# A change to a kernel

A Trainium2 kernel in Tile for eight cores. Each change is traced through the code before it is run; then its result is given, and at the end why.

## The inputs

From the reference program:

~~~python
kernel_name = 'mk_xattn_ffn_d1_seqx_r8_d2ed59'
~~~

The reference program's inputs, by name, type and shape, before any split over the cores:

~~~text
x: bfloat16 [8, 128, 256]
ctx_2048: bfloat16 [8, 128, 256]
L0_xattn_Wq: bfloat16 [256, 256]
L0_xattn_Wk: bfloat16 [64, 256]
L0_xattn_Wv: bfloat16 [64, 256]
L0_xattn_Wfc: bfloat16 [256, 256]
L0_xattn_bfc: bfloat16 [256]
L0_ffn_Wr: bfloat16 [64, 256]
L0_ffn_router_bias: bfloat16 [64]
L0_ffn_affinity: bfloat16 [64, 4]
L0_ffn_te_W1: bfloat16 [128, 256]
L0_ffn_te_b1: bfloat16 [128]
L0_ffn_te_W2: bfloat16 [4, 128]
L0_ffn_te_b2: bfloat16 [4]
L0_ffn_Wg: bfloat16 [64, 256, 64]
L0_ffn_Wu: bfloat16 [64, 256, 64]
L0_ffn_Wd: bfloat16 [64, 64, 256]
L0_ffn_Sg: bfloat16 [2, 256, 256]
L0_ffn_Su: bfloat16 [2, 256, 256]
L0_ffn_Sd: bfloat16 [2, 256, 256]
~~~

## The kernel

This version passes the check below.

~~~python
import concourse.bass as bass
import concourse.tile as tile
from concourse import mybir
from concourse.kernels.custom_comms.operand import DstId, remote_transfer
from concourse.libnrt import PhysicalAddress, get_dma_mask_from_physical, logical_to_physical_core_id
from concourse.masks import make_identity
F32 = mybir.dt.float32
BF = mybir.dt.bfloat16
ACT = mybir.ActivationFunctionType
OP = mybir.AluOpType
AX = mybir.AxisListType
def input_shard_spec():
    return {
        "x": (("core_a", "core_b", "hbm"), None, None),
        "ctx_2048": (("core_a", "core_b", "hbm"), None, None),
    }
def route(arm):
    there = logical_to_physical_core_id(arm.logical - arm.logical % 8, arm.node_id_4, trn_type="TRN2")
    return arm.pa, PhysicalAddress.from_phys(there), get_dma_mask_from_physical(arm.pa.phys, there)
def kernel(tc, ins, outs):
    nc = tc.nc
    out = outs[0]
    T, D, E, F = 128, 256, 64, 64
    SC = 1.0 / (8.0 ** 0.5)
    I = {k.replace("L0_xattn_", "").replace("L0_ffn_", ""): v for k, v in ins.items()}
    with tc.sbuf_pool(name="w", bufs=1) as wp, tc.sbuf_pool(name="s", bufs=1) as sp, \
            tc.sbuf_pool(name="r", bufs=3) as rp, \
            tc.manual_schedule(engines={mybir.EngineType.Activation, mybir.EngineType.PE, mybir.EngineType.DVE}):
        small = [sp]
        def S(shape, dt=BF, name=None):
            return small[0].tile(shape, dt, name=name)
        front = tc.psum_pool(name="front", bufs=2)
        pool = [front.__enter__()]
        exact_now = [False]
        BANKS = {"sc": 2, "big": 2}
        BUFS = {"warm": 1, "pv": 1, "big": 3}
        def PS(tag="t", dt=F32):
            n = BANKS.get(tag, 1) * 2048 // mybir.dt.size(dt)
            return pool[0].tile([128, n], dt, name=tag, tag=tag, bufs=BUFS.get(tag, 2))
        wm = PS("warm")
        junk = S([128, 512], BF, "junk")
        nc.vector.memset(junk[:], 0.0)
        def warm(n, cols=256):
            for _ in range(0 if exact_now[0] else n):
                nc.tensor.matmul(wm[:, 0:cols], lhsT=junk[:, 0:128], rhs=junk[:, 0:cols], start=True, stop=True)
        ident = S([128, 128], BF, "ident")
        make_identity(nc, ident[:])
        xp = S([T, D + 2], BF, "x_sb")
        x = xp[:, 0:D]
        ctx = S([T, D], BF, "ctx_sb")
        Wq = S([128, 2, D], BF, "Wq_sb")
        Wk = S([128, D], BF, "Wk_sb")
        Wv = S([64, D], BF, "Wv_sb")
        Wfc = S([128, 2, D], BF, "Wfc_sb")
        Wr = S([64, D], BF, "Wr_sb")
        W1 = S([128, D], BF, "W1_sb")
        W2 = S([4, 128], BF, "W2_sb")
        b1 = S([128, 1], BF, "b1_sb")
        b2 = S([128, 4], BF, "b2_sb")
        rb = S([128, 64], BF, "rb_sb")
        aff = S([128, 64, 4], BF, "aff_sb")
        bfp = S([128, D + 2], BF, "bfc_sb")
        bfc = bfp[:, 0:D]
        nc.sync.dma_start(out=x, in_=I["x"][0])
        nc.scalar.dma_start(out=ctx[:], in_=I["ctx_2048"][0])
        nc.scalar.preload_act_table_set("natural_log_exp_and_others")
        nc.sync.dma_start(out=Wq[:], in_=I["Wq"][:, :].rearrange("(c p) d -> p c d", p=128))
        nc.sync.dma_start(out=Wk[:], in_=I["Wk"][:, :].unsqueeze(0).to_broadcast([2, 64, D]))
        nc.gpsimd.dma_start(out=Wv[:], in_=I["Wv"][:, :])
        nc.sync.dma_start(out=Wfc[:], in_=I["Wfc"][:, :].rearrange("(c p) d -> p c d", p=128))
        nc.gpsimd.dma_start(out=bfc, in_=I["bfc"][:].partition_broadcast(128))
        nc.sync.dma_start(out=Wr[:], in_=I["Wr"][:, :])
        nc.sync.dma_start(out=W1[:], in_=I["te_W1"][:, :])
        nc.gpsimd.dma_start(out=W2[:], in_=I["te_W2"][:, :])
        nc.gpsimd.dma_start(out=b1[:], in_=I["te_b1"][:].unsqueeze(1))
        nc.gpsimd.dma_start(out=b2[:], in_=I["te_b2"][:].partition_broadcast(128))
        nc.gpsimd.dma_start(out=rb[:], in_=I["router_bias"][:].partition_broadcast(128))
        nc.gpsimd.dma_start(out=aff[:], in_=I["affinity"][:, :].partition_broadcast(128))
        Sg = wp.tile([128, 4, 256], BF, name="Sg")
        Su = wp.tile([128, 4, 256], BF, name="Su")
        Sd = wp.tile([128, 4, 256], BF, name="Sd")
        nc.sync.dma_start(out=Sg[:], in_=I["Sg"][:, :, :].rearrange("r (p k) h -> (r p) k h", k=4))
        nc.sync.dma_start(out=Su[:], in_=I["Su"][:, :, :].rearrange("r (p k) h -> (r p) k h", k=4))
        Wg, Wu, Wd = [], [], []
        NQ = 4
        n = 32 // NQ
        def load_gu(src, c, name):
            t = wp.tile([128, n, 4, 64], BF, name=f"{name}{c}")
            v = src[:, :, :].rearrange("(r i) (p k) f -> r p i (k f)", r=2, k=4)
            for r in range(2):
                nc.sync.dma_start(out=t[64 * r:64 * r + 64].rearrange("p i k f -> p i (k f)"),
                                  in_=v[r, :, c * n:(c + 1) * n])
            return t
        def load_d(c):
            t = wp.tile([128, 2, n // 2, 256], BF, name=f"Wd{c}")
            v = I["Wd"][:, :, :].rearrange("(r j two) f d -> (two f) r j d", r=2, two=2)
            for r in range(2):
                nc.sync.dma_start(out=t[:, r], in_=v[:, r, c * n // 2:(c + 1) * n // 2])
            return t
        for c in range(NQ):
            Wg.append(load_gu(I["Wg"], c, "Wg"))
            Wu.append(load_gu(I["Wu"], c, "Wu"))
        nc.sync.dma_start(out=Sd[:], in_=I["Sd"][:, :, :].rearrange("i (b p) d -> p (i b) d", p=128))
        for c in range(NQ):
            Wd.append(load_d(c))
        eps = S([128, 1], F32, "eps")
        nc.vector.memset(eps[:], 1e-5)
        csh = S([128, 1], F32, "csh")
        nc.vector.memset(csh[:], -16.0)
        ones = S([128, 128], BF, "ones")
        nc.vector.memset(ones[:], 1.0 / 128)
        avg = S([128, 1], BF, "avg")
        nc.vector.memset(avg[:], 1.0 / 256)
        nc.vector.memset(xp[:, D:D + 1], 0.0)
        nc.vector.memset(bfp[:, D:D + 1], 0.0)
        gmask = S([128, 4], F32, "gmask")
        idv = ident[:].rearrange("p (a g d) -> p g a d", a=4, g=4)
        W1p = S([128, 4, 64], BF, "W1p")
        nc.gpsimd.tensor_copy(out=W1p[:], in_=W1[:].rearrange("h (p k) -> h k p", k=4))
        Wrp = S([64, 4, 64], BF, "Wrp")
        nc.gpsimd.tensor_copy(out=Wrp[:], in_=Wr[:].rearrange("h (p k) -> h k p", k=4))
        va = S([128, 8, 9], BF, "va")
        nc.vector.memset(va[:, :, 8:9], 1.0)
        def tposes(pieces, tag="t", dt=BF):
            ps = PS(tag, dt)
            o = 0
            for a in pieces:
                P, M = a.shape
                nc.tensor.transpose(ps[0:M, o:o + P], a, ident[0:P, 0:P])
                o += P
            return ps
        st = S([128, 6], F32, "st1")
        mv = S([128, 2], F32, "mv1")
        rs1 = S([128, 1], F32, "rs1")
        xn = S([T, D], BF, "xn")
        nc.vector.bn_stats(out=st[:], in_=x)
        nc.vector.bn_aggr(out=mv[:], in_=st[:])
        nc.scalar.activation(out=rs1[:], in_=mv[:, 1:2], func=ACT.Ln, bias=eps[:])
        nc.scalar.activation(out=rs1[:], in_=rs1[:], func=ACT.Exp, scale=-0.5)
        nc.vector.tensor_reduce(out=gmask[:], in_=idv, axis=AX.XY, op=OP.add)
        nc.vector.tensor_scalar(out=xn[:], in0=x, scalar1=mv[:, 0:1], scalar2=rs1[:],
                                op0=OP.subtract, op1=OP.mult)
        warm(5, 512)
        ctxT = S([128, 2, 128], BF, "ctxT")
        ps = tposes([ctx[:, 0:128], ctx[:, 128:256]])
        nc.scalar.copy(out=ctxT[:], in_=ps[:, 0:256].rearrange("p (a b) -> p a b", a=2))
        warm(1, 192)
        WqT0 = S([128, 2, 128], BF, "WqT0")
        WqT1 = S([128, 2, 128], BF, "WqT1")
        WqT = [WqT0, WqT1]
        for k in range(2):
            ps = tposes([Wq[:, c, k * 128:(k + 1) * 128] for c in range(2)], "t" if k else "pv")
            psv = ps[:, 0:256].rearrange("p (g jl jh d) -> p jh jl g d", g=8, jl=2, jh=2)
            for jh in range(2):
                eng = nc.scalar.copy if k else nc.vector.tensor_copy
                eng(out=WqT[k][:, jh, :].rearrange("p (jl g d) -> p jl g d", jl=2, g=8), in_=psv[:, jh])
        WkT = S([128, 2, 128], BF, "WkT")
        ps = tposes([Wk[:, 0:128], Wk[:, 128:256]], "sc", BF)
        nc.vector.tensor_copy(out=WkT[:], in_=ps[:, 0:256].rearrange("p (a b) -> p a b", a=2))
        warm(1, 64)
        xnT = S([128, 2, 128], BF, "xnT")
        ps = tposes([xn[:, 0:128], xn[:, 128:256]], "sc", BF)
        nc.vector.tensor_copy(out=xnT[:], in_=ps[:, 0:256].rearrange("p (a b) -> p a b", a=2))
        warm(1, 192)
        kp1 = PS("sc")
        kp0 = PS("pv")
        for kp in (kp1, kp0):
            for k in range(2):
                nc.tensor.matmul(kp[:, 0:128], lhsT=WkT[:, k, :], rhs=ctxT[:, k, :], start=(k == 0), stop=(k == 1))
        kT0 = S([128, 2, 128], BF, "kT0")
        kT1 = S([128, 2, 128], BF, "kT1")
        kTm = [kT0, kT1]
        nc.vector.tensor_tensor(out=kT0[:], in0=kp0[:, 0:128].unsqueeze(1).to_broadcast([128, 2, 128]),
                                in1=gmask[:, 0:2].unsqueeze(2).to_broadcast([128, 2, 128]), op=OP.mult)
        for b in range(2):
            nc.scalar.activation(out=kT1[:, b, :], in_=kp1[:, 0:128], func=ACT.Copy, scale=gmask[:, 2 + b:3 + b])
        qT = S([128, 2, 128], BF, "qT")
        for jh in range(2):
            qps = PS()
            for k in range(2):
                nc.tensor.matmul(qps[:, 0:128], lhsT=WqT[k][:, jh, :], rhs=xnT[:, k, :], start=(k == 0), stop=(k == 1))
            (nc.vector.tensor_copy if jh else nc.scalar.copy)(out=qT[:, jh], in_=qps[:, 0:128])
        mb = S([128, 1], F32, "mb")
        nmx = S([128, 1], F32, "nmx")
        nc.vector.reduce_sum(out=mb[:], in_=bfc, axis=AX.X)
        nc.vector.scalar_tensor_tensor(out=nmx[:], in0=mb[:], scalar=-1.0 / 256, in1=mv[:, 0:1], op0=OP.mult,
                                       op1=OP.subtract)
        WvT = S([128, 2, 64], BF, "WvT")
        WfcT = S([128, 2, 258], BF, "WfcT")
        wsum = S([128, 2], F32, "wsum")
        Wr2 = S([128, 2, 64], BF, "Wr2")
        Wr4 = S([64, 4, 64], BF, "Wr4")
        W1T = S([128, 2, 128], BF, "W1T")
        W2T = S([128, 4], F32, "W2T")
        b1f = S([128, 1], F32, "b1f")
        nc.gpsimd.tensor_copy(out=b1f[:], in_=b1[:])
        affh = S([128, 64, 4], F32, "affh")
        nc.gpsimd.tensor_scalar(out=affh[:], in0=aff[:], scalar1=0.5, scalar2=None, op0=OP.mult)
        y = S([128, 256], BF, "y")
        every = S([128, 8, 256], BF, "every")
        nc.gpsimd.memset(every[:], 0.0)
        bad = S([1, 1], mybir.dt.int32, "bad")
        fronts = [front]
        def run(exact):
            exact_now[0] = exact
            PT = S([128, 2, 2, 2, 2, 2, 128], BF, "PT")
            def block_keys(Q, gh, gl, jl):
                rows = slice(64 * jl + 32 * Q, 64 * jl + 32 * Q + 32)
                kz = rp.tile([128, 128], BF, name="kz")
                nc.vector.memset(kz[:], 0.0)
                nc.vector.tensor_copy(out=kz[rows], in_=kTm[gh][rows, gl, :])
                return kz
            order = [(Q, gh, gl, jl, jh) for Q in range(2) for gh in range(2) for gl in range(2) for jl in range(2)
                     for jh in range(2)]
            nmT = None
            def negated_max():
                nm = S([128, 128], BF, "nm")
                nc.vector.memset(nm[:], 0.0)
                for Q in range(2):
                    for gh in range(2):
                        sps = PS("sc")
                        for gl in range(2):
                            for jl in range(2):
                                kz = block_keys(Q, gh, gl, jl)
                                for jh in range(2):
                                    o = (gl * 4 + jl * 2 + jh) * 128
                                    nc.tensor.matmul(sps[:, o:o + 128], lhsT=qT[:, jh, :], rhs=kz[:], start=True, stop=True)
                        c = (Q * 2 + gh) * 8
                        nc.vector.tensor_reduce(out=nm[:, c:c + 8], in_=sps[:].rearrange("p (h k) -> p h k", k=128),
                                                axis=AX.X, op=OP.max, negate=True)
                t = S([128, 128], BF, "nmT")
                ps = tposes([nm[:]])
                nc.vector.tensor_copy(out=t[:], in_=ps[:, 0:128])
                return t
            def scores_exact(Q, gh):
                sps = PS("sc")
                for gl in range(2):
                    for jl in range(2):
                        kz = block_keys(Q, gh, gl, jl)
                        for jh in range(2):
                            o = jl * 512 + gl * 256 + jh * 128
                            c = order.index((Q, gh, gl, jl, jh))
                            nc.tensor.matmul(sps[:, o:o + 128], lhsT=kz[:], rhs=qT[:, jh, :], start=True, stop=False)
                            nc.tensor.matmul(sps[:, o:o + 128], lhsT=ident[:, c:c + 1].to_broadcast([128, 128]), rhs=nmT[:],
                                             start=False, stop=True)
                nc.scalar.activation(out=PT[:, Q, gh].rearrange("p a b c q -> p (a b c q)"), in_=sps[:],
                                     func=ACT.Exp, scale=SC)
            def scores(Q, gh):
                if exact:
                    return scores_exact(Q, gh)
                sps = PS("sc")
                for gl in range(2):
                    for jl in range(2):
                        rows = slice(64 * jl + 32 * Q, 64 * jl + 32 * Q + 32)
                        nc.tensor.matmul(sps[:, jl * 512 + gl * 256:jl * 512 + gl * 256 + 256],
                                         lhsT=kTm[gh][rows, gl, :], rhs=qT[rows].rearrange("p a b -> p (a b)"),
                                         start=True, stop=True, tile_position=(64 * jl + 32 * Q, 0))
                nc.scalar.activation(out=PT[:, Q, gh].rearrange("p a b c q -> p (a b c q)"), in_=sps[:],
                                     func=ACT.Exp, scale=SC, bias=csh[:])
            pv = PS("pv")[:, 0:288]
            def weighted_values(Q, gh):
                for jl in range(2):
                    for gl in range(2):
                        for jh in range(2):
                            g = 4 * Q + 2 * gh + gl
                            h = 4 * g + 2 * jl + jh
                            nc.tensor.matmul(pv[:, h * 9:(h + 1) * 9], lhsT=PT[:, Q, gh, jl, gl, jh, :], rhs=va[:, g, :],
                                             start=True, stop=True)
            ao = S([128, 32, 8], BF, "ao")
            rden = S([128, 32], F32, "rden")
            aoT0 = S([128, 128], BF, "aoT0")
            aoT1 = S([128, 128], BF, "aoT1")
            aoT = [aoT0, aoT1]
            def normalise(h0, n):
                pvv = pv.rearrange("p (h c) -> p h c", c=9)[:, h0:h0 + n]
                nc.vector.reciprocal(out=rden[:, h0:h0 + n], in_=pvv[:, :, 8])
                nc.vector.tensor_tensor(out=ao[:, h0:h0 + n], in0=pvv[:, :, 0:8],
                                        in1=rden[:, h0:h0 + n].unsqueeze(2).to_broadcast([128, n, 8]), op=OP.mult)
            def check():
                lo = S([128, 32], F32, "lo")
                cnt = S([128, 32], BF, "cnt")
                nc.gpsimd.tensor_scalar(out=lo[:], in0=rden[:], scalar1=1e-30, scalar2=None, op0=OP.is_ge)
                nc.gpsimd.tensor_scalar(out=cnt[:], in0=rden[:], scalar1=1e30, scalar2=None, op0=OP.is_le)
                nc.gpsimd.tensor_tensor(out=cnt[:], in0=cnt[:], in1=lo[:], op=OP.mult)
                return cnt
            def flip(Q):
                ps = tposes([ao[:, 16 * Q:16 * Q + 16].rearrange("p h d -> p (h d)")])
                nc.vector.tensor_copy(out=aoT[Q][:], in_=ps[:, 0:128])
            if exact:
                nc.scalar.preload_act_table_set("natural_log_exp_and_others")
                nmT = negated_max()
            warm(1, 512)
            scores(0, 0)
            if not exact:
                ps = tposes([Wv[:, 0:128], Wv[:, 128:256]])
                nc.vector.tensor_copy(out=WvT[:], in_=ps[:, 0:128].rearrange("p (a b) -> p a b", a=2))
            scores(0, 1)
            if not exact:
                warm(1, 512)
                vps = PS()[:, 0:64]
                for k in range(2):
                    nc.tensor.matmul(vps, lhsT=ctxT[:, k, :], rhs=WvT[:, k, :], start=(k == 0), stop=(k == 1))
                nc.vector.tensor_copy(out=va[:, :, 0:8], in_=vps.rearrange("p (g d) -> p g d", d=8))
                ps = tposes([Wfc[:, c, k * 128:(k + 1) * 128] for k in range(2) for c in range(2)])
                wps = PS()[:, 0:2]
                for k in range(2):
                    for c in range(2):
                        nc.tensor.matmul(wps[:, k:k + 1], lhsT=Wfc[:, c, k * 128:(k + 1) * 128], rhs=avg[:],
                                         start=(c == 0), stop=(c == 1))
                psv = ps[:, 0:512].rearrange("p (k o) -> p k o", k=2)
                nc.vector.tensor_copy(out=wsum[:], in_=wps)
                for k in range(2):
                    nc.vector.tensor_scalar(out=WfcT[:, k, 0:256], in0=psv[:, k], scalar1=wsum[:, k:k + 1], scalar2=None,
                                            op0=OP.subtract)
                nc.vector.tensor_copy(out=WfcT[:, :, 256:257], in_=wsum[:].unsqueeze(2))
            scores(1, 0)
            weighted_values(0, 0)
            warm(1, 512)
            scores(1, 1)
            weighted_values(0, 1)
            normalise(0, 16)
            if not exact:
                ps = tposes([W1p[:, 2 * k:2 * k + 2, :].rearrange("h k p -> h (k p)") for k in range(2)] + [W2[:]])
                nc.vector.tensor_scalar(out=W1T[:], in0=ps[:, 0:256].rearrange("p (a b) -> p a b", a=2), scalar1=1.0 / 128,
                                        scalar2=None, op0=OP.mult)
                nc.vector.tensor_copy(out=W2T[:], in_=ps[:, 256:260])
            warm(2, 384)
            flip(0)
            weighted_values(1, 0)
            pr = PS("sc")
            nc.tensor.matmul(pr[:, 0:257], lhsT=ident[:], rhs=xp[:, 0:257], start=True, stop=False)
            nc.tensor.matmul(pr[:, 0:257], lhsT=ones[:], rhs=bfp[:, 0:257], start=False, stop=False)
            weighted_values(1, 1)
            normalise(16, 16)
            pr0 = PS()
            nc.tensor.matmul(pr0[:, 0:257], lhsT=ident[:], rhs=xp[:, 0:257], start=True, stop=False)
            nc.tensor.matmul(pr0[:, 0:257], lhsT=ones[:], rhs=bfp[:, 0:257], start=False, stop=False)
            for p in (pr0, pr):
                nc.tensor.matmul(p[:, 0:257], lhsT=aoT0[:], rhs=WfcT[:, 0, 0:257], start=False, stop=False)
            warm(1)
            flip(1)
            if not exact:
                ps = tposes([Wrp[:, 2 * k:2 * k + 2, :].rearrange("h k p -> h (k p)") for k in range(2)] +
                            [Wrp[:, k, :] for k in range(4)], "sc", BF)
                nc.vector.tensor_copy(out=Wr2[:], in_=ps[:, 0:128].rearrange("p (a b) -> p a b", a=2))
                nc.vector.tensor_copy(out=Wr4[:], in_=ps[0:64, 128:384].rearrange("p (a b) -> p a b", a=4))
            for p in (pr0, pr):
                nc.tensor.matmul(p[:, 0:257], lhsT=aoT1[:], rhs=WfcT[:, 1, 0:257], start=False, stop=True)
            warm(4)
            xc2 = S([T, 4, 64], BF, "xc2")
            nc.scalar.activation(out=xc2[:], in_=pr0[:, 0:256].rearrange("t (p k) -> t k p", k=4), func=ACT.Identity,
                                 bias=nmx[:])
            st2 = S([128, 6], F32, "st2")
            mv2 = S([128, 2], F32, "mv2")
            rs2 = S([128, 1], F32, "rs2")
            nc.vector.bn_stats(out=st2[:], in_=pr[:, 0:256])
            nc.vector.bn_aggr(out=mv2[:], in_=st2[:])
            rr = S([128, 2], BF, "rr")
            xc = S([T, 4, 64], F32, "xc")
            nc.vector.tensor_scalar(out=xc[:], in0=pr[:, 0:256].rearrange("t (p k) -> t k p", k=4), scalar1=nmx[:],
                                    scalar2=None, op0=OP.add)
            x2a = S([128, 2, 128], BF, "x2a")
            x2b = S([128, 2, 128], BF, "x2b")
            x2T = [x2a, x2b]
            for j in range(2):
                ps = PS("t", BF)
                for k in range(2):
                    for r in range(2):
                        nc.tensor.transpose(ps[64 * r:64 * r + 64, k * 128:(k + 1) * 128], xc2[:, 2 * j + k, :], ident[:],
                                            tile_position=(0, 64 * r))
                (nc.vector.tensor_copy if j else nc.scalar.copy)(
                    out=x2T[j][:], in_=ps[:, 0:256].rearrange("p (k t) -> p k t", k=2))
            warm(2)
            nc.scalar.activation(out=rs2[:], in_=mv2[:, 1:2], func=ACT.Ln, bias=eps[:])
            nc.scalar.activation(out=rs2[:], in_=rs2[:], func=ACT.Exp, scale=-0.5)
            nc.scalar.preload_act_table(ACT.Gelu)
            xl = S([T, 4, 64], BF, "xl")
            nc.vector.tensor_tensor(out=xl[:], in0=xc[:], in1=xc2[:], op=OP.subtract)
            nc.vector.tensor_copy(out=rr[:, 0:1], in_=rs2[:])
            nc.vector.tensor_tensor(out=rr[:, 1:2], in0=rs2[:], in1=rr[:, 0:1], op=OP.subtract)
            cnt = None if exact else check()
            mean1 = S([128, 1], F32, "mean1")
            nc.vector.tensor_tensor(out=mean1[:], in0=pr[:, 256:257], in1=nmx[:], op=OP.subtract)
            fronts[-1].__exit__(None, None, None)
            back = tc.psum_pool(name="back", bufs=2, reuse_waits="tile")
            pool[0] = back.__enter__()
            hs = {}
            def gateup_mm(G, psv, which, k0=0, k1=4):
                for k in range(k0, k1):
                    for r in range(2):
                        if G == 0:
                            w = (Su if which else Sg)[64 * r:64 * r + 64, k, :]
                        else:
                            c, i0 = divmod((G - 1) * 4, n)
                            w = (Wu if which else Wg)[c][64 * r:64 * r + 64, i0:i0 + 4, k, :]
                        nc.tensor.matmul(psv[:, r, which, :], lhsT=x2T[k // 2][64 * r:64 * r + 64, k % 2, :], rhs=w,
                                         start=(k == 0), stop=(k == 3))
            sgs = {}
            def hidden_a(G, psv):
                sgs[G] = rp.tile([128, 2, 256], BF, name="sg")
                nc.scalar.activation(out=sgs[G][:], in_=psv[:, :, 0, :], func=ACT.Silu, scale=rs2[:])
            def hidden_c(G, psv):
                ub = rp.tile([128, 2, 256], BF, name="ub", bufs=2)
                nc.scalar.activation(out=ub[:], in_=psv[:, :, 1, :], func=ACT.Copy, scale=rs2[:])
                h = rp.tile([128, 2, 256], BF, name="h", bufs=9)
                hs[G] = h
                return lambda: nc.vector.tensor_tensor(out=h[:], in0=ub[:], in1=sgs[G][:], op=OP.mult)
            def hidden_b(G, psv):
                h = rp.tile([128, 2, 256], BF, name="h", bufs=9)
                nc.vector.scalar_tensor_tensor(out=h[:], in0=psv[:, :, 1, :], scalar=rs2[:], in1=sgs[G][:],
                                               op0=OP.mult, op1=OP.mult)
                hs[G] = h
            def gu_tile(G):
                return PS("big")[:].rearrange("p (r w h) -> p r w h", r=2, w=2)
            def sub_max(src, n, name):
                mx = S([128, 1], F32, name + "mx")
                u = S([128, n], F32, name + "u")
                nc.vector.tensor_reduce(out=mx[:], in_=src, axis=AX.X, op=OP.max)
                nc.vector.tensor_scalar(out=u[:], in0=src, scalar1=mx[:], scalar2=1.0, op0=OP.subtract, op1=OP.subtract)
                return u
            def silus(u, n, name):
                a_ = S([128, n], F32, name + "a")
                b_ = S([128, n], F32, name + "b")
                nc.scalar.activation(out=b_[:], in_=u[:], func=ACT.Silu, scale=-1.0)
                nc.scalar.activation(out=a_[:], in_=u[:], func=ACT.Silu)
                return a_, b_
            def neg_exp(ab, n, name, between=None):
                a_, b_ = ab
                nc.vector.reciprocal(out=b_[:], in_=b_[:])
                if between:
                    between()
                e = S([128, n], F32, name + "e")
                z = S([128, 1], F32, name + "z")
                nc.vector.scalar_tensor_tensor(out=e[:], in0=a_[:], scalar=1.0, in1=b_[:], op0=OP.mult, op1=OP.mult,
                                               accum_out=z[:])
                return e, z
            rps = PS()
            xmp = rps[:, 64:66]
            h1p = rps[:, 68:69]
            tdp = rps[:, 72:76]
            lgp = rps[:, 0:64]
            gt = {}
            gt[0] = gu_tile(0)
            gateup_mm(0, gt[0], 0)
            xhj = [xc2[:, 2 * j:2 * j + 2, :].rearrange("t k p -> t (k p)") for j in range(2)]
            xlj = [xl[:, 2 * j:2 * j + 2, :].rearrange("t k p -> t (k p)") for j in range(2)]
            for j in range(2):
                nc.tensor.matmul(xmp[:, j:j + 1], lhsT=xhj[j], rhs=rr[:, 0:1], start=True, stop=False)
                nc.tensor.matmul(xmp[:, j:j + 1], lhsT=xhj[j], rhs=rr[:, 1:2], start=False, stop=False)
                nc.tensor.matmul(xmp[:, j:j + 1], lhsT=xlj[j], rhs=rr[:, 0:1], start=False, stop=True)
            xm = S([128, 2, 2], BF, "xm")
            nc.vector.tensor_copy(out=xm[:, 0], in_=xmp)
            nc.vector.tensor_tensor(out=xm[:, 1], in0=xmp, in1=xm[:, 0], op=OP.subtract)
            gateup_mm(0, gt[0], 1, 0, 2)
            for j in range(2):
                for f in range(2):
                    nc.tensor.matmul(h1p, lhsT=W1T[:, j, :], rhs=xm[:, f, j:j + 1], start=(j + f == 0), stop=(j + f == 2))
            h1 = S([128, 128], F32, "h1")
            nc.scalar.activation(out=h1[:], in_=h1p.to_broadcast([128, 128]), func=ACT.Gelu, bias=b1f[:])
            nc.scalar.preload_act_table(ACT.Silu)
            ps = tposes(xlj)
            xlT = S([128, 2, 128], BF, "xlT")
            nc.vector.tensor_copy(out=xlT[:], in_=ps[:, 0:256].rearrange("p (a b) -> p a b", a=2))
            gateup_mm(0, gt[0], 1, 2, 4)
            nc.tensor.matmul(tdp, lhsT=h1[:], rhs=W2T[:], start=True, stop=True)
            td = S([128, 4], F32, "td")
            nc.vector.tensor_tensor(out=td[:], in0=tdp, in1=b2[:], op=OP.add)
            ab = silus(sub_max(td[:], 4, "td"), 4, "td")
            gt[1] = gu_tile(1)
            gateup_mm(1, gt[1], 0)
            for j in range(2):
                nc.tensor.matmul(lgp, lhsT=xlT[:, j, :], rhs=Wr2[:, j, :], start=(j == 0), stop=False)
            for k in range(4):
                nc.tensor.matmul(lgp, lhsT=x2T[k // 2][0:64, k % 2, :], rhs=Wr4[:, k, :], start=False, stop=(k == 3))
            gateup_mm(1, gt[1], 1)
            gt[2] = gu_tile(2)
            gateup_mm(2, gt[2], 0)
            gateup_mm(2, gt[2], 1)
            lg0 = S([128, 64], F32, "lg0")
            nc.vector.tensor_scalar(out=lg0[:], in0=lgp, scalar1=rs2[:], scalar2=None, op0=OP.mult)
            def gateup(G):
                gt[G] = gu_tile(G)
                gateup_mm(G, gt[G], 0)
                gateup_mm(G, gt[G], 1)
            hidden_a(0, gt[0])
            hidden_a(1, gt[1])
            fin1 = hidden_c(1, gt[1])
            hidden_a(2, gt[2])
            fin2 = hidden_c(2, gt[2])
            te, tz = neg_exp(ab, 4, "td")
            nc.vector.reciprocal(out=tz[:], in_=tz[:])
            hidden_b(0, gt[0])
            prod = S([128, 64, 4], F32, "prod")
            nc.vector.tensor_tensor(out=prod[:], in0=affh[:], in1=te[:].unsqueeze(1).to_broadcast([128, 64, 4]), op=OP.mult)
            dsum = S([128, 64], F32, "dsum")
            nc.vector.reduce_sum(out=dsum[:], in_=prod[:], axis=AX.X)
            lg = S([128, 64], F32, "lg")
            nc.vector.scalar_tensor_tensor(out=lg[:], in0=dsum[:], scalar=tz[:], in1=lg0[:], op0=OP.mult, op1=OP.add)
            u = sub_max(lg[:], 64, "lg")
            lb = S([128, 64], F32, "lb")
            nc.gpsimd.tensor_tensor(out=lb[:], in0=lg[:], in1=rb[:], op=OP.add)
            fin1()
            ab = silus(u, 64, "lg")
            t8 = S([128, 8], F32, "t8")
            nc.vector.max(out=t8[:], in_=lb[:])
            gateup(3)
            hidden_a(3, gt[3])
            e, z = neg_exp(ab, 64, "lg", lambda: hidden_b(3, gt[3]))
            gateup(4)
            hidden_a(4, gt[4])
            e4 = S([128, 64], F32, "e4")
            s4 = S([128, 1], F32, "s4")
            nc.vector.scalar_tensor_tensor(out=e4[:], in0=lb[:], scalar=t8[:, 3:4], in1=e[:], op0=OP.is_ge, op1=OP.mult,
                                           accum_out=s4[:])
            den = S([128, 1], F32, "den")
            nc.vector.scalar_tensor_tensor(out=den[:], in0=z[:], scalar=1e-8, in1=s4[:], op0=OP.mult, op1=OP.add)
            hidden_b(4, gt[4])
            nc.vector.reciprocal(out=den[:], in_=den[:])
            comb = S([128, 64], BF, "comb")
            nc.vector.tensor_scalar(out=comb[:], in0=e4[:], scalar1=den[:], scalar2=None, op0=OP.mult)
            cvw = comb[:].rearrange("t (r i) -> t r i", r=2)
            def weigh(G):
                i0 = (G - 1) * 4
                cx = rp.tile([128, 2, 4, 64], BF, name="cx", bufs=4)
                nc.gpsimd.tensor_copy(out=cx[:], in_=cvw[:, :, i0:i0 + 4].unsqueeze(3).to_broadcast([128, 2, 4, 64]))
                h2 = rp.tile([128, 2, 256], BF, name="h2", bufs=4)
                nc.vector.tensor_tensor(out=h2[:], in0=hs[G][:], in1=cx[:].rearrange("t r i f -> t r (i f)"), op=OP.mult)
                hs[G] = h2
            def turn(G, tag):
                h = hs[G]
                hT = rp.tile([128, 4, 128], BF, name="hT", bufs=4)
                ps = tposes([h[:, t // 2, (t % 2) * 128:(t % 2) * 128 + 128] for t in range(4)], tag, BF)
                hs[G] = hT
                def evict():
                    nc.scalar.copy(out=hT[:], in_=ps[:, 0:512].rearrange("p (a b) -> p a b", a=4))
                return evict
            acc = PS()[:, 0:256]
            def down(G):
                for t in range(4):
                    r, b = divmod(t, 2)
                    if G == 0:
                        w = Sd[:, t, :]
                    else:
                        c, j0 = divmod((G - 1) * 2, n // 2)
                        w = Wd[c][:, r, j0 + b, :]
                    nc.tensor.matmul(acc, lhsT=hs[G][:, t, :], rhs=w, start=(G == 0 and t == 0), stop=(G == 8 and t == 3))
            gateup(5)
            hidden_a(5, gt[5])
            ev = turn(0, "t")
            ev()
            hidden_b(5, gt[5])
            fin2()
            gateup(6)
            hidden_a(6, gt[6])
            down(0)
            weigh(1)
            hidden_b(6, gt[6])
            gateup(7)
            hidden_a(7, gt[7])
            ev = turn(1, "t")
            ev()
            weigh(2)
            hidden_b(7, gt[7])
            weigh(3)
            gateup(8)
            hidden_a(8, gt[8])
            down(1)
            ev = turn(2, "big")
            ev()
            weigh(4)
            hidden_b(8, gt[8])
            weigh(5)
            cps = PS()
            good = S([1, 1], F32, "good")
            for G in range(3, 9):
                ev = turn(G, "big")
                if G < 6:
                    weigh(G + 3)
                if G == 5 and not exact:
                    nc.tensor.matmul(cps[0:1, 0:32], lhsT=avg[:], rhs=cnt[:], start=True, stop=True)
                    nc.vector.tensor_reduce(out=good[:], in_=cps[0:1, 0:32], axis=AX.X, op=OP.add)
                    nc.vector.tensor_scalar(out=bad[:], in0=good[:], scalar1=15.99, scalar2=None, op0=OP.is_lt)
                ev()
                down(G - 1)
            down(8)
            nc.vector.scalar_tensor_tensor(out=y[:].rearrange("t (p k) -> t p k", k=4),
                                           in0=acc.rearrange("t (p k) -> t p k", k=4), scalar=mean1[:],
                                           in1=xc[:].rearrange("t k p -> t p k"), op0=OP.add, op1=OP.add)
            back.__exit__(None, None, None)
        run(False)
        trouble = nc.values_load(bad[0:1, 0:1], min_val=0, max_val=1,
                                 skip_runtime_bounds_check_because="it is the result of a comparison")
        with tc.If(trouble > 0, preferred_fallthrough_block=False):
            with tc.sbuf_pool(name="again", bufs=1) as again:
                small[0] = again
                fronts.append(tc.psum_pool(name="front2", bufs=2))
                pool[0] = fronts[-1].__enter__()
                run(True)
            small[0] = sp
        with tc.collective(replica_groups=[list(range(8))], shared_outs=[every[:]], sems=1) as cc:
            (recv,) = cc.sems
            for arm in tc.SwitchCoreId([mybir.EngineType.Pool], n=512):
                rank = arm.logical % 8
                here, there, legal = route(arm)
                engines = [e for e in range(16) if legal >> e & 1]
                half = engines[:8] if len(engines) == 8 or rank % 2 else engines[8:]
                cc.remote_dma_fused([remote_transfer(
                    dst_ids=[DstId(rid=there.rid, pnc=there.pnc)], dma_engine_mask=sum(1 << e for e in half),
                    remote_sem=recv.sem, src=y[:], dst=every[:, rank, :])])
                if rank == 0:
                    cc.wait_inc(recv, 64, acquire=[every[:]])
        nc.sync.dma_start(out=out[:, :, :].rearrange("r p f -> p r f"), in_=every[:])
~~~

## The check

Each version is built for the chip and then run in the instruction-level simulator with its race detector on. The run must end, and the outputs must be finite and agree with the reference within bounds. A version can fail by a data race, a semaphore race, a deadlock, NaN or inf, wrong values, a read of memory that it has not written, or a refusal by the build. The simulator fills memory that was never written with NaN and refuses most reads of bytes that still belong to an earlier tile. Tile gives a tile its slot at its first write; tiles of one tag take their slots in the order in which the code first writes them, while other ready work may be reordered; a deadlock over slots is found when the kernel is built.

## Change 1, to the kernel above

~~~diff
--- before.py
+++ after.py
@@ -115,10 +115,15 @@
         nc.vector.memset(bfp[:, D:D + 1], 0.0)
         gmask = S([128, 4], F32, "gmask")
         idv = ident[:].rearrange("p (a g d) -> p g a d", a=4, g=4)
+        id32 = S([128, 32], BF, "id32")
+        for a in range(4):
+            nc.gpsimd.tensor_copy(out=id32[32 * a:32 * a + 32, :], in_=ident[32 * a:32 * a + 32, 32 * a:32 * a + 32])
         W1p = S([128, 4, 64], BF, "W1p")
         nc.gpsimd.tensor_copy(out=W1p[:], in_=W1[:].rearrange("h (p k) -> h k p", k=4))
         Wrp = S([64, 4, 64], BF, "Wrp")
         nc.gpsimd.tensor_copy(out=Wrp[:], in_=Wr[:].rearrange("h (p k) -> h k p", k=4))
+        sel = S([128, 32, 64], BF, "sel")
+        nc.gpsimd.tensor_copy(out=sel[:], in_=id32[:].unsqueeze(2).to_broadcast([128, 32, 64]))
         va = S([128, 8, 9], BF, "va")
         nc.vector.memset(va[:, :, 8:9], 1.0)
         def tposes(pieces, tag="t", dt=BF):
@@ -373,6 +378,8 @@
             warm(2)
             nc.scalar.activation(out=rs2[:], in_=mv2[:, 1:2], func=ACT.Ln, bias=eps[:])
             nc.scalar.activation(out=rs2[:], in_=rs2[:], func=ACT.Exp, scale=-0.5)
+            xs = S([T, 4, 64], BF, "xs")
+            nc.scalar.activation(out=xs[:], in_=xc[:], func=ACT.Copy, scale=rs2[:])
             nc.scalar.preload_act_table(ACT.Gelu)
             xl = S([T, 4, 64], BF, "xl")
             nc.vector.tensor_tensor(out=xl[:], in0=xc[:], in1=xc2[:], op=OP.subtract)
@@ -385,30 +392,38 @@
             back = tc.psum_pool(name="back", bufs=2, reuse_waits="tile")
             pool[0] = back.__enter__()
             hs = {}
-            def gateup_mm(G, psv, which, k0=0, k1=4):
+            def shared_mm(psv, which, k0=0, k1=4):
                 for k in range(k0, k1):
                     for r in range(2):
-                        if G == 0:
-                            w = (Su if which else Sg)[64 * r:64 * r + 64, k, :]
-                        else:
-                            c, i0 = divmod((G - 1) * 4, n)
-                            w = (Wu if which else Wg)[c][64 * r:64 * r + 64, i0:i0 + 4, k, :]
-                        nc.tensor.matmul(psv[:, r, which, :], lhsT=x2T[k // 2][64 * r:64 * r + 64, k % 2, :], rhs=w,
-                                         start=(k == 0), stop=(k == 3))
+                        nc.tensor.matmul(psv[:, r, which, :], lhsT=x2T[k // 2][64 * r:64 * r + 64, k % 2, :],
+                                         rhs=(Su if which else Sg)[64 * r:64 * r + 64, k, :], start=(k == 0), stop=(k == 3))
+            xsT = S([128, 4, 128], BF, "xsT")
+            def expert_mm(G, psv, which, b0=0, b1=2):
+                c, i0 = divmod((G - 1) * 4, n)
+                W = (Wu if which else Wg)[c]
+                for b in range(b0, b1):
+                    for k in range(4):
+                        for r in range(2):
+                            rows = slice(64 * r, 64 * r + 64)
+                            for e in range(2):
+                                nc.tensor.matmul(psv[64 * e:64 * e + 64, r, which, b * 128:b * 128 + 128],
+                                                 lhsT=W[rows, i0 + 2 * b + e, k, :], rhs=xsT[rows, k, :],
+                                                 start=(k == 0), stop=(k == 3), tile_position=(64 * r, 64 * e))
             sgs = {}
-            def hidden_a(G, psv):
+            ubs = {}
+            def hidden_a(G):
                 sgs[G] = rp.tile([128, 2, 256], BF, name="sg")
-                nc.scalar.activation(out=sgs[G][:], in_=psv[:, :, 0, :], func=ACT.Silu, scale=rs2[:])
-            def hidden_c(G, psv):
-                ub = rp.tile([128, 2, 256], BF, name="ub", bufs=2)
-                nc.scalar.activation(out=ub[:], in_=psv[:, :, 1, :], func=ACT.Copy, scale=rs2[:])
+                nc.scalar.activation(out=sgs[G][:], in_=gt[G][:, :, 0, :], func=ACT.Silu, scale=rs2[:] if G == 0 else 1.0)
+            def hidden_u(G, eng):
+                ubs[G] = rp.tile([128, 2, 256], BF, name="ub", bufs=2)
+                if G == 0:
+                    nc.vector.tensor_scalar(out=ubs[G][:], in0=gt[G][:, :, 1, :], scalar1=rs2[:], scalar2=None, op0=OP.mult)
+                else:
+                    nc.scalar.copy(out=ubs[G][:], in_=gt[G][:, :, 1, :])
+            def hidden_b(G):
                 h = rp.tile([128, 2, 256], BF, name="h", bufs=9)
-                hs[G] = h
-                return lambda: nc.vector.tensor_tensor(out=h[:], in0=ub[:], in1=sgs[G][:], op=OP.mult)
-            def hidden_b(G, psv):
-                h = rp.tile([128, 2, 256], BF, name="h", bufs=9)
-                nc.vector.scalar_tensor_tensor(out=h[:], in0=psv[:, :, 1, :], scalar=rs2[:], in1=sgs[G][:],
-                                               op0=OP.mult, op1=OP.mult)
+                lin = ubs[G][:] if G in ubs else gt[G][:, :, 1, :]
+                nc.vector.tensor_tensor(out=h[:], in0=lin, in1=sgs[G][:], op=OP.mult)
                 hs[G] = h
             def gu_tile(G):
                 return PS("big")[:].rearrange("p (r w h) -> p r w h", r=2, w=2)
@@ -441,55 +456,62 @@
             lgp = rps[:, 0:64]
             gt = {}
             gt[0] = gu_tile(0)
-            gateup_mm(0, gt[0], 0)
+            shared_mm(gt[0], 0)
             xhj = [xc2[:, 2 * j:2 * j + 2, :].rearrange("t k p -> t (k p)") for j in range(2)]
             xlj = [xl[:, 2 * j:2 * j + 2, :].rearrange("t k p -> t (k p)") for j in range(2)]
+            xps = tposes(xlj)
             for j in range(2):
                 nc.tensor.matmul(xmp[:, j:j + 1], lhsT=xhj[j], rhs=rr[:, 0:1], start=True, stop=False)
                 nc.tensor.matmul(xmp[:, j:j + 1], lhsT=xhj[j], rhs=rr[:, 1:2], start=False, stop=False)
                 nc.tensor.matmul(xmp[:, j:j + 1], lhsT=xlj[j], rhs=rr[:, 0:1], start=False, stop=True)
+            for k in range(4):
+                for r in range(2):
+                    nc.tensor.transpose(xps[64 * r:64 * r + 64, 256 + k * 128:384 + k * 128], xs[:, k, :], ident[:],
+                                        tile_position=(0, 64 * r))
             xm = S([128, 2, 2], BF, "xm")
             nc.vector.tensor_copy(out=xm[:, 0], in_=xmp)
             nc.vector.tensor_tensor(out=xm[:, 1], in0=xmp, in1=xm[:, 0], op=OP.subtract)
-            gateup_mm(0, gt[0], 1, 0, 2)
+            xlT = S([128, 2, 128], BF, "xlT")
+            nc.vector.tensor_copy(out=xsT[:], in_=xps[:, 256:768].rearrange("p (k t) -> p k t", k=4))
+            nc.vector.tensor_copy(out=xlT[:], in_=xps[:, 0:256].rearrange("p (a b) -> p a b", a=2))
+            shared_mm(gt[0], 1, 0, 2)
             for j in range(2):
                 for f in range(2):
                     nc.tensor.matmul(h1p, lhsT=W1T[:, j, :], rhs=xm[:, f, j:j + 1], start=(j + f == 0), stop=(j + f == 2))
             h1 = S([128, 128], F32, "h1")
             nc.scalar.activation(out=h1[:], in_=h1p.to_broadcast([128, 128]), func=ACT.Gelu, bias=b1f[:])
             nc.scalar.preload_act_table(ACT.Silu)
-            ps = tposes(xlj)
-            xlT = S([128, 2, 128], BF, "xlT")
-            nc.vector.tensor_copy(out=xlT[:], in_=ps[:, 0:256].rearrange("p (a b) -> p a b", a=2))
-            gateup_mm(0, gt[0], 1, 2, 4)
+            cnt = None if exact else check()
+            shared_mm(gt[0], 1, 2, 4)
+            gt[1] = gu_tile(1)
+            expert_mm(1, gt[1], 0, 0, 1)
             nc.tensor.matmul(tdp, lhsT=h1[:], rhs=W2T[:], start=True, stop=True)
             td = S([128, 4], F32, "td")
             nc.vector.tensor_tensor(out=td[:], in0=tdp, in1=b2[:], op=OP.add)
-            ab = silus(sub_max(td[:], 4, "td"), 4, "td")
-            gt[1] = gu_tile(1)
-            gateup_mm(1, gt[1], 0)
+            tu = sub_max(td[:], 4, "td")
+            hidden_u(0, nc.vector)
+            ab = silus(tu, 4, "td")
             for j in range(2):
                 nc.tensor.matmul(lgp, lhsT=xlT[:, j, :], rhs=Wr2[:, j, :], start=(j == 0), stop=False)
             for k in range(4):
                 nc.tensor.matmul(lgp, lhsT=x2T[k // 2][0:64, k % 2, :], rhs=Wr4[:, k, :], start=False, stop=(k == 3))
-            gateup_mm(1, gt[1], 1)
-            gt[2] = gu_tile(2)
-            gateup_mm(2, gt[2], 0)
-            gateup_mm(2, gt[2], 1)
+            expert_mm(1, gt[1], 0, 1, 2)
+            expert_mm(1, gt[1], 1)
             lg0 = S([128, 64], F32, "lg0")
             nc.vector.tensor_scalar(out=lg0[:], in0=lgp, scalar1=rs2[:], scalar2=None, op0=OP.mult)
             def gateup(G):
                 gt[G] = gu_tile(G)
-                gateup_mm(G, gt[G], 0)
-                gateup_mm(G, gt[G], 1)
-            hidden_a(0, gt[0])
-            hidden_a(1, gt[1])
-            fin1 = hidden_c(1, gt[1])
-            hidden_a(2, gt[2])
-            fin2 = hidden_c(2, gt[2])
+                expert_mm(G, gt[G], 0)
+                expert_mm(G, gt[G], 1)
+            gateup(2)
+            gateup(3)
+            hidden_a(0)
+            hidden_a(1)
+            hidden_u(1, nc.scalar)
+            hidden_a(2)
+            hidden_u(2, nc.scalar)
             te, tz = neg_exp(ab, 4, "td")
             nc.vector.reciprocal(out=tz[:], in_=tz[:])
-            hidden_b(0, gt[0])
             prod = S([128, 64, 4], F32, "prod")
             nc.vector.tensor_tensor(out=prod[:], in0=affh[:], in1=te[:].unsqueeze(1).to_broadcast([128, 64, 4]), op=OP.mult)
             dsum = S([128, 64], F32, "dsum")
@@ -499,41 +521,18 @@
             u = sub_max(lg[:], 64, "lg")
             lb = S([128, 64], F32, "lb")
             nc.gpsimd.tensor_tensor(out=lb[:], in0=lg[:], in1=rb[:], op=OP.add)
-            fin1()
             ab = silus(u, 64, "lg")
+            hidden_b(0)
+            hidden_a(3)
+            hidden_b(1)
             t8 = S([128, 8], F32, "t8")
             nc.vector.max(out=t8[:], in_=lb[:])
-            gateup(3)
-            hidden_a(3, gt[3])
-            e, z = neg_exp(ab, 64, "lg", lambda: hidden_b(3, gt[3]))
             gateup(4)
-            hidden_a(4, gt[4])
-            e4 = S([128, 64], F32, "e4")
-            s4 = S([128, 1], F32, "s4")
-            nc.vector.scalar_tensor_tensor(out=e4[:], in0=lb[:], scalar=t8[:, 3:4], in1=e[:], op0=OP.is_ge, op1=OP.mult,
-                                           accum_out=s4[:])
-            den = S([128, 1], F32, "den")
-            nc.vector.scalar_tensor_tensor(out=den[:], in0=z[:], scalar=1e-8, in1=s4[:], op0=OP.mult, op1=OP.add)
-            hidden_b(4, gt[4])
-            nc.vector.reciprocal(out=den[:], in_=den[:])
-            comb = S([128, 64], BF, "comb")
-            nc.vector.tensor_scalar(out=comb[:], in0=e4[:], scalar1=den[:], scalar2=None, op0=OP.mult)
-            cvw = comb[:].rearrange("t (r i) -> t r i", r=2)
-            def weigh(G):
-                i0 = (G - 1) * 4
-                cx = rp.tile([128, 2, 4, 64], BF, name="cx", bufs=4)
-                nc.gpsimd.tensor_copy(out=cx[:], in_=cvw[:, :, i0:i0 + 4].unsqueeze(3).to_broadcast([128, 2, 4, 64]))
-                h2 = rp.tile([128, 2, 256], BF, name="h2", bufs=4)
-                nc.vector.tensor_tensor(out=h2[:], in0=hs[G][:], in1=cx[:].rearrange("t r i f -> t r (i f)"), op=OP.mult)
-                hs[G] = h2
-            def turn(G, tag):
-                h = hs[G]
-                hT = rp.tile([128, 4, 128], BF, name="hT", bufs=4)
-                ps = tposes([h[:, t // 2, (t % 2) * 128:(t % 2) * 128 + 128] for t in range(4)], tag, BF)
-                hs[G] = hT
-                def evict():
-                    nc.scalar.copy(out=hT[:], in_=ps[:, 0:512].rearrange("p (a b) -> p a b", a=4))
-                return evict
+            def turn(ev=nc.scalar.copy):
+                h = hs[0]
+                ps = tposes([h[:, t // 2, (t % 2) * 128:(t % 2) * 128 + 128] for t in range(4)])
+                hs[0] = rp.tile([128, 2, 256], BF, name="hT", bufs=1)
+                ev(out=hs[0][:], in_=ps[:, 0:512].rearrange("p (a b) -> p a b", a=2))
             acc = PS()[:, 0:256]
             def down(G):
                 for t in range(4):
@@ -543,46 +542,80 @@
                     else:
                         c, j0 = divmod((G - 1) * 2, n // 2)
                         w = Wd[c][:, r, j0 + b, :]
-                    nc.tensor.matmul(acc, lhsT=hs[G][:, t, :], rhs=w, start=(G == 0 and t == 0), stop=(G == 8 and t == 3))
+                    nc.tensor.matmul(acc, lhsT=hs[G][:, r, b * 128:b * 128 + 128], rhs=w, start=(G == 0 and t == 0),
+                                     stop=(G == 8 and t == 3))
+            e, z = neg_exp(ab, 64, "lg")
+            hidden_a(4)
+            hidden_b(3)
+            e4 = S([128, 64], F32, "e4")
+            s4 = S([128, 1], F32, "s4")
+            nc.vector.scalar_tensor_tensor(out=e4[:], in0=lb[:], scalar=t8[:, 3:4], in1=e[:], op0=OP.is_ge, op1=OP.mult,
+                                           accum_out=s4[:])
+            den = S([128, 1], F32, "den")
+            nc.vector.scalar_tensor_tensor(out=den[:], in0=z[:], scalar=1e-8, in1=s4[:], op0=OP.mult, op1=OP.add)
+            hidden_b(2)
+            nc.vector.reciprocal(out=den[:], in_=den[:])
             gateup(5)
-            hidden_a(5, gt[5])
-            ev = turn(0, "t")
-            ev()
-            hidden_b(5, gt[5])
-            fin2()
+            turn()
+            hidden_a(5)
+            comb = S([128, 2, 64], BF, "comb")
+            nc.vector.tensor_scalar(out=comb[:], in0=e4[:].unsqueeze(1).to_broadcast([128, 2, 64]), scalar1=den[:],
+                                    scalar2=None, op0=OP.mult)
+            hidden_b(4)
+            ps = tposes([comb[:].rearrange("t a b -> t (a b)")])
+            combT = S([128, 128], BF, "combT")
+            nc.vector.tensor_copy(out=combT[:], in_=ps[:, 0:128])
             gateup(6)
-            hidden_a(6, gt[6])
+            hidden_a(6)
+            hidden_b(5)
+            cbs = {}
+            def spread(G0):
+                ts = [PS("big")[:].rearrange("p (r g b t) -> p r g b t", r=2, g=2, b=2) for q in range(2)]
+                for g in range(2):
+                    for b in range(2):
+                        for q in range(2):
+                            for r in range(2):
+                                i = (G0 - 1 + 2 * q + g) * 4 + 2 * b
+                                rows = slice(64 * q + 32 * r, 64 * q + 32 * r + 32)
+                                nc.tensor.matmul(ts[q][:, r, g, b, :], lhsT=sel[rows, i:i + 2, :].rearrange("e i f -> e (i f)"),
+                                                 rhs=combT[rows, :], start=True, stop=True,
+                                                 tile_position=(64 * q + 32 * r, 0))
+                for q in range(2):
+                    for g in range(2):
+                        cbs[G0 + 2 * q + g] = ts[q][:, :, g]
+            def weigh(G):
+                cx = rp.tile([128, 2, 2, 128], BF, name="cx", bufs=4)
+                nc.scalar.copy(out=cx[:], in_=cbs[G])
+                h2 = rp.tile([128, 2, 256], BF, name="h2", bufs=4)
+                nc.vector.tensor_tensor(out=h2[:], in0=hs[G][:], in1=cx[:].rearrange("p r b t -> p r (b t)"), op=OP.mult)
+                hs[G] = h2
+            spread(1)
             down(0)
+            hidden_b(6)
             weigh(1)
-            hidden_b(6, gt[6])
+            weigh(2)
             gateup(7)
-            hidden_a(7, gt[7])
-            ev = turn(1, "t")
-            ev()
-            weigh(2)
-            hidden_b(7, gt[7])
+            hidden_a(7)
             weigh(3)
+            hidden_b(7)
             gateup(8)
-            hidden_a(8, gt[8])
+            hidden_a(8)
+            weigh(4)
+            hidden_b(8)
             down(1)
-            ev = turn(2, "big")
-            ev()
-            weigh(4)
-            hidden_b(8, gt[8])
-            weigh(5)
+            down(2)
+            spread(5)
+            down(3)
+            down(4)
             cps = PS()
             good = S([1, 1], F32, "good")
-            for G in range(3, 9):
-                ev = turn(G, "big")
-                if G < 6:
-                    weigh(G + 3)
-                if G == 5 and not exact:
+            for G in range(5, 9):
+                weigh(G)
+                if G == 8 and not exact:
                     nc.tensor.matmul(cps[0:1, 0:32], lhsT=avg[:], rhs=cnt[:], start=True, stop=True)
                     nc.vector.tensor_reduce(out=good[:], in_=cps[0:1, 0:32], axis=AX.X, op=OP.add)
                     nc.vector.tensor_scalar(out=bad[:], in0=good[:], scalar1=15.99, scalar2=None, op0=OP.is_lt)
-                ev()
-                down(G - 1)
-            down(8)
+                down(G)
             nc.vector.scalar_tensor_tensor(out=y[:].rearrange("t (p k) -> t p k", k=4),
                                            in0=acc.rearrange("t (p k) -> t p k", k=4), scalar=mean1[:],
                                            in1=xc[:].rearrange("t k p -> t p k"), op0=OP.add, op1=OP.add)
~~~

### Trace

1. The diff, hunk by hunk.
 - Hunk 1 adds `id32` [128,32] and `sel` [128,32,64], both written on gpsimd.
 - Hunk 2 adds `xs`, a ScalarE Copy of `xc` scaled by `rs2`, before the Gelu preload.
 - Hunk 3 splits `gateup_mm` into `shared_mm` (group 0) and `expert_mm` (transposed output in tag `big`), adds `xsT`, and replaces `hidden_c` with `hidden_u` (`ub`, bufs 2).
 - Hunk 4 builds `xps` (tag `t`), moves the `xlT` work, calls `check()` again, and puts `gateup(2)` and `gateup(3)` before `hidden_a(0)`.
 - Hunk 5 moves the `hidden_b` calls and makes `turn` serve group 0 only.
 - Hunk 6 adds a doubled `comb`, `combT`, `spread` (two `big` tiles per call), a `weigh` that reads PSUM, and a new order of `down`.

2. `sel`: is it right on every partition? The copies for a=0..3 put `ident[32a:32a+32, 32a:32a+32]` into `id32` on the same rows, so id32[32a+j, j]=1. `sel[p,e,f]` is id32[p,e] repeated 64 times. Source and destination partitions agree, and both memories are SBUF, which is legal for gpsimd. The growth is about 4.2 KB per partition beside roughly 48 KB of expert weights, so space is not close.

3. `xs` reads `xc` and `rs2`. `xc` is written by the earlier `nc.vector.tensor_scalar(out=xc[:]...)`, and `rs2` by the Exp just above. Copy is filler in every table set, per the Trainium skill's page "ScalarE: Activation LUTs", so the preload order does no harm.

4. PSUM space: `big` is 3 x 2 banks and `t` is 2 x 1, eight in all. `xps` has 1024 bf16 columns; the last transpose ends at 384+3*128=768. The `xlj` pieces use 0:256 and the `xs` pieces 256:768, so nothing overlaps. Both readers, `xsT` and `xlT`, come after all of them.

5. `expert_mm` mathematics. G=1: c=0, i0=0. For b=0, e=1, the output is `psv[64:128, r, which, 0:128]`, from `W[rows, 1, k, :]` [64,64] and `xsT[rows,k,:]` [64,128]: hidden by tokens. G=4: divmod(12,8) = (1,4). G=8: divmod(28,8) = (3,4), and the last expert index is 4+2+1=7, inside n=8. `load_gu` orders features as (p k), and `xs` is laid out t k p, so row 64r+p of slice k is feature 4p+k on both sides.

6. Does `start=(k == 0)` erase an open sum? A gt tile holds r=0 in one bank and r=1 in the next (r stride 512 fp32). e=0 and e=1 write different quadrants. The PSUM page says a zero region is the bank times the written quadrants. All four k of b=0 finish before b=1 starts, and `which` is outermost, so only closed sums lose their bits. Row tile r stays in its own bank; the two column tiles share a bank on disjoint partitions, which that page permits.

7. `down` with transposed tiles: partition 64e+f matches `Wd` rows `(two f)`. Expert (G-1)*4+2b+e has pair index (G-1)*2+b, which is `j0 + b`. For group 0, `turn` puts piece t=2r+b at column t*128, read back as `[:, r, b*128:...]`. These agree.

8. Scaling. Group 0 keeps tokens on partitions, with `rs2` in `hidden_a(0)` and `hidden_u(0)`. Groups 1 to 8 carry it in `xs`, so scale 1.0 and a plain copy are right. The bf16 rounding of `xs` replaces that of `xc2`, at a comparable relative size. The router still uses the split `xc2`/`xl` path.

9. `spread`: combT row 64q+32r+j is expert 32r+j, since `comb` is repeated twice. G0=1, q=0, g=0, b=0 gives i=0; G0=5, q=g=b=1 gives i=(4+3)*4+2=30, slice 30:32, in range. The four row tiles go to four banks (ts[q], bank r), so no two row tiles share one. Each is a single start/stop matmul. `cbs` entries are [128,2,2,128], the shape of `cx`.

10. `big` slots: gt0, gt1, gt2, then gt3 in gt0's slot. `gateup(3)` stands before `hidden_a(0)`; can that lock? gt0's readers are `hidden_u(0)` on DVE, earlier, and `hidden_a(0)` on ACT. ACT ahead of it has only Gelu and the td Silus, whose chain (`tdp`, `td`, `tu`) precedes `gateup(2)` on PE. Nothing there waits on gt3, so the wait clears.

11. The remaining slots: gt4 takes gt1 (`a1`,`u1`), gt5 takes gt2 (`a2`,`u2`), gt6 takes gt3 (`a3`,`b3`). ts0 and ts1 take gt4 and gt5 (`b4`,`b5`, both earlier). gt7 takes gt6 after `hidden_b(6)`. gt8 takes ts0 after `weigh(1)` and `weigh(2)`. `spread(5)` needs ts1 (after `weigh(4)`) and gt7. `weigh(4)` on ACT follows `hidden_a(8)`, whose `gateup(8)` is earlier on PE than `spread(5)`. No cycle forms.

12. `ub` has two slots. ub2 on ACT needs ub0 freed by `hidden_b(0)`, which the code places after `silus(u, 64, "lg")`. Does DVE reach it without that Silu? DVE ahead holds the td `neg_exp`, `prod`, `dsum`, `lg` and `sub_max`; these need the td Silus and `lg0` only. The lg reciprocal comes after `hidden_b(0)` on DVE, so the apparent loop is open.

13. `sg` with three slots: sg3 waits on `hidden_b(0)`, sg4 on `hidden_b(1)`, sg5 on `hidden_b(3)` or `hidden_b(2)`; sg6 likewise has earlier releases. None of those DVE instructions waits on the ScalarE one it frees. `h` uses nine tiles of nine; `cx` and `h2` number 5 waits for group 1's multiply and `down(1)`, already ahead.

14. Tag `t`: rps, xps, `turn`, comb transpose, `acc`, `cps` in order of first write. rps ends with `lg0` and xps with `xlT`. `acc` starts in `down(0)` after both transposes are written, their copies needing nothing from it. `cps` takes the other slot, so it cannot clear the open sum in `acc`.

15. The first `check()` before `mean1` is not in a hunk and stays, so `lo` and `cnt` are allocated twice in a pool of one buffer. The first pair has only its gpsimd accesses, so it is released before the second pair's write; `cps` reads the rebound second `cnt`. Redundant, and harmless.

16. Every name is filled before use: `hs[1]` to `hs[8]` by `hidden_b` before each `weigh`, `combT` before `spread`, `xsT` before `expert_mm(1, ...)`. VectorE reads at most one PSUM tensor: `hidden_b` pairs gt with SBUF `sg`. The collective is untouched.

17. No fault was found. The riskiest new access is the gt3 write ahead of gt0's release, closed by `hidden_a(0)` lying on ScalarE behind only the td Silus; next is ub2, closed by `hidden_b(0)` preceding the lg `neg_exp` on DVE. The forecast is a pass, with the residual doubt in slot handling by the builder.

Verdict before the run: it passes the check (chance of passing: 77 in 100).

### Result

The version passed the check.

## Why change 1 passed

A near version deadlocked:

~~~text
concourse.bass_interp.DeadlockException: Deadlock detected!
Tile big_1148 (needed by I-1150, InstMatmult from kernel.py::584) is waiting for a slot of tag 'big' (without tag= or offset=, a tile's tag is its name) of pool 'back' (bufs=3); all of that tag's slots are held by big_1016, big_1083, big_947.
If the tiles on a line above must be live at the same time, raise bufs= for their tag or give some of them another tag.
Core 0, ins I-1151, InstMatmult from kernel.py::584 deadlocked waiting for instruction I-1150, InstMatmult from kernel.py::584 to start in instruction I-1151
[cut]
~~~

From that version to this one:

~~~diff
--- before.py
+++ after.py
@@ -563,5 +563,4 @@
                                     scalar2=None, op0=OP.mult)
             hidden_b(4)
-            down(0)
             ps = tposes([comb[:].rearrange("t a b -> t (a b)")])
             combT = S([128, 128], BF, "combT")
@@ -570,7 +569,4 @@
             hidden_a(6)
             hidden_b(5)
-            gateup(7)
-            hidden_a(7)
-            gateup(8)
             cbs = {}
             def spread(G0):
@@ -595,12 +591,16 @@
                 hs[G] = h2
             spread(1)
+            down(0)
+            hidden_b(6)
             weigh(1)
-            hidden_b(6)
+            weigh(2)
+            gateup(7)
+            hidden_a(7)
+            weigh(3)
+            hidden_b(7)
+            gateup(8)
             hidden_a(8)
-            weigh(2)
-            hidden_b(7)
-            weigh(3)
+            weigh(4)
             hidden_b(8)
-            weigh(4)
             down(1)
             down(2)
~~~

The tightest resource is tag `big`: `BUFS` gives it three slots, and DVE and Activation are under `manual_schedule`, so their code order holds.

Here `spread(1)` comes before `gateup(7)`. Its two tiles take the slots of groups 4 and 5, freed by `hidden_b(4)` and `hidden_b(5)`, both earlier. Group 7's tile takes group 6's slot, freed by `hidden_b(6)`, which stands before `weigh(1)`. Group 8's tile waits only for the first spread tile, whose readers are the copies in `weigh(1)` and `weigh(2)`, both ahead of `gateup(8)`.

The near version placed `gateup(7)` and `gateup(8)` before `spread(1)`. Groups 6, 7 and 8 then held all three slots: they are the `big_947`, `big_1016` and `big_1083` of the message. Counted from the hunk header `-570,7`, line 584 is the matmul in `spread`, so `big_1148` is the first spread tile. A slot could come only from `hidden_b(6)`, `hidden_b(7)` or group 8's readers. On DVE, `hidden_b(6)` stood behind `weigh(1)`'s multiply, which needs that spread tile; on Activation, `hidden_a(8)` stood behind its copy. That is a cycle.

The deciding rule, that a tile waits at its first write while its tag's slots are all held, comes from the message and the stated slot rule.

On a chip. No chip run of this version is shown, and a pass in the simulator leaves that open.

The trace in hindsight. The forecast was right. Step 11 decided it: "ts0 and ts1 take gt4 and gt5" and "gt7 takes gt6 after `hidden_b(6)`" name the releases that the near version lost. Step 17 ranked gt3 and ub2 as riskiest; the near run shows that the place was the first spread tile.

Step 10, "ACT ahead of it has only Gelu and the td Silus", is false: `nc.scalar.preload_act_table(ACT.Silu)` is there too, and it waits on no `big` tile. Step 12, "these need the td Silus and `lg0` only", is false: `prod` also reads `affh`, written much earlier on gpsimd. Step 17's "behind only the td Silus" leaves out the Gelu and that preload as well. Step 14 gives the first writes of tag `t` as "rps, xps", which is the wrong way round: `tposes(xlj)` writes `xps` before the first `xmp` matmul writes `rps`. Step 7's "which is `j0 + b`" holds only inside chunk `c`: the pair index (G-1)*2+b is c*4 + j0 + b, and `Wd[c]` supplies the c*4. None of these changes the conclusion.

The pass settles step 17's doubt about slot handling and step 15's second `check()`, for the simulator.

To carry over. When new tiles join a tag already used by a pipeline, list its first writes in code order and check that the instruction freeing each needed slot does not stand, on its in-order engine, behind an instruction that needs the waiting tile, as its reader or through one.
